# Reordering the projection phase into twelve slots per token group, with the next group's first two transposes pulled forward and the weight-quantisation chunks spread over the slots

A Trainium2 kernel in raw Bass, reviewed for correctness before it was run.

## The reference

~~~python
import numpy as np
import jax
import jax.numpy as jnp
def _softmax(x, axis=-1):
    return jax.nn.softmax(x, axis=axis)
def _gelu(x):
    return jax.nn.gelu(x, approximate=True)
def _silu(x):
    return jax.nn.silu(x)
def _sigmoid(x):
    return jax.nn.sigmoid(x)
def _layernorm(x, axis=-1, eps=1e-05):
    m = jnp.mean(x, axis=axis, keepdims=True)
    v = jnp.var(x, axis=axis, keepdims=True)
    return (x - m) / jnp.sqrt(v + eps)
def _scatter_add(tgt, idx, src, axis=0):
    return tgt.at[idx].add(src)
def _segment_sum(src, seg, n):
    return jax.ops.segment_sum(src, seg, n)
kernel_name = 'mk_prb_d1_jaxref_r4_321df6'
def setup_inputs(seed: int=0):
    np.random.seed(seed)
    _w = jnp.asarray
    def _L0_attn_setup():
        import jax, jax.numpy as jnp
        import numpy as np
        NUM_HEADS = 16
        ROPE_BASE = 10000.0
        def _rotate_half(x):
            half = x.shape[-1] // 2
            x1, x2 = (x[..., :half], x[..., half:])
            return jnp.concatenate((-x2, x1), axis=-1)
        def _rope_cos_sin(seq_len, dim, dtype):
            inv_freq = 1.0 / ROPE_BASE ** (jnp.arange(0, dim, 2, dtype=jnp.float32) / dim)
            t = jnp.arange(seq_len, dtype=jnp.float32)
            freqs = jnp.einsum('i,j->ij', t, inv_freq)
            emb = jnp.concatenate((freqs, freqs), axis=-1)
            return (emb.astype(dtype), None)
        key = jax.random.key(seed)
        k1, k2, k3 = jax.random.split(key, 3)
        B, S, D = (4, 256, 512)
        return {'hidden_states': jax.random.normal(k1, (B, S, D), dtype=jnp.float32), 'w_qkv': jax.random.normal(k2, (3 * D, D), dtype=jnp.float32) * 0.02, 'b_qkv': jax.random.normal(k3, (3 * D,), dtype=jnp.float32) * 0.02}
    _L0_attn_in = _L0_attn_setup()
    def _L0_ffn_setup():
        import jax, jax.numpy as jnp
        import numpy as np
        GROUP_SIZE = 64
        def ternary_quant(w_fp32, g=GROUP_SIZE):
            w = w_fp32.astype(jnp.bfloat16)
            w_g = w.reshape(-1, g)
            scale = jnp.clip(jnp.mean(jnp.abs(w_g), axis=-1, keepdims=True), 1e-08, None)
            q = jnp.clip(jnp.round(w_g / scale), -1, 1)
            w_hat = (q * scale).reshape(w.shape)
            return w + jax.lax.stop_gradient(w_hat - w)
        def rms_norm(x):
            eps = jnp.finfo(x.dtype).eps.astype(jnp.float32)
            xf = x.astype(jnp.float32)
            inv = jax.lax.rsqrt(jnp.mean(xf * xf, axis=-1, keepdims=True) + eps)
            return (xf * inv).astype(x.dtype)
        key = jax.random.key(seed)
        k1, k2, k3 = jax.random.split(key, 3)
        B, S, D = (2, 512, 512)
        H = 4 * D
        x = jax.random.normal(k1, (B, S, D), dtype=jnp.float32).astype(jnp.bfloat16)
        w_gate_up = jax.random.normal(k2, (2 * H, D), dtype=jnp.float32) * 0.02
        w_proj = jax.random.normal(k3, (D, H), dtype=jnp.float32) * 0.02
        return {'x': x, 'w_gate_up': w_gate_up, 'w_proj': w_proj}
    _L0_ffn_in = _L0_ffn_setup()
    _d = {'L0_attn_hidden_states': _L0_attn_in['hidden_states'], 'L0_attn_w_qkv': _L0_attn_in['w_qkv'], 'L0_attn_b_qkv': _L0_attn_in['b_qkv'], 'L0_ffn_w_gate_up': _L0_ffn_in['w_gate_up'], 'L0_ffn_w_proj': _L0_ffn_in['w_proj']}
    _x0 = _d['L0_attn_hidden_states']
    _d['L0_attn_hidden_states'] = jax.random.normal(jax.random.fold_in(jax.random.key(seed), 1), (1, 4096, 512), dtype=_x0.dtype)
    del _x0
    return _d
def reference(L0_attn_hidden_states, L0_attn_w_qkv, L0_attn_b_qkv, L0_ffn_w_gate_up, L0_ffn_w_proj):
    def _L0_attn_ref(hidden_states, w_qkv, b_qkv):
        import jax, jax.numpy as jnp
        import numpy as np
        NUM_HEADS = 16
        ROPE_BASE = 10000.0
        def _rotate_half(x):
            half = x.shape[-1] // 2
            x1, x2 = (x[..., :half], x[..., half:])
            return jnp.concatenate((-x2, x1), axis=-1)
        def _rope_cos_sin(seq_len, dim, dtype):
            inv_freq = 1.0 / ROPE_BASE ** (jnp.arange(0, dim, 2, dtype=jnp.float32) / dim)
            t = jnp.arange(seq_len, dtype=jnp.float32)
            freqs = jnp.einsum('i,j->ij', t, inv_freq)
            emb = jnp.concatenate((freqs, freqs), axis=-1)
            return (emb.astype(dtype), None)
        B, S, D = hidden_states.shape
        H = NUM_HEADS
        hd = D // H
        qkv = jnp.einsum('bsd,ed->bse', hidden_states, w_qkv) + b_qkv
        qkv = qkv.reshape(B, S, H, 3 * hd)
        q = jnp.transpose(qkv[..., :hd], (0, 2, 1, 3))
        k = jnp.transpose(qkv[..., hd:2 * hd], (0, 2, 1, 3))
        v = jnp.transpose(qkv[..., 2 * hd:], (0, 2, 1, 3))
        emb, _ = _rope_cos_sin(S, hd, hidden_states.dtype)
        cos = jnp.cos(emb)[None, None, :, :]
        sin = jnp.sin(emb)[None, None, :, :]
        q = q * cos + _rotate_half(q) * sin
        k = k * cos + _rotate_half(k) * sin
        norm = jnp.sqrt(jnp.asarray(hd, dtype=jnp.float32)).astype(q.dtype)
        scores = jnp.einsum('bhqd,bhkd->bhqk', q, k) / norm
        causal = jnp.tril(jnp.ones((S, S), dtype=bool))[None, None]
        mask_value = jnp.finfo(scores.dtype).min
        scores = jnp.where(causal, scores, mask_value)
        attn = jax.nn.softmax(scores, axis=-1)
        out = jnp.einsum('bhqk,bhkd->bhqd', attn, v)
        return jnp.transpose(out, (0, 2, 1, 3)).reshape(B, S, D)
    def _L0_ffn_ref(x, w_gate_up, w_proj):
        import jax, jax.numpy as jnp
        import numpy as np
        GROUP_SIZE = 64
        def ternary_quant(w_fp32, g=GROUP_SIZE):
            w = w_fp32.astype(jnp.bfloat16)
            w_g = w.reshape(-1, g)
            scale = jnp.clip(jnp.mean(jnp.abs(w_g), axis=-1, keepdims=True), 1e-08, None)
            q = jnp.clip(jnp.round(w_g / scale), -1, 1)
            w_hat = (q * scale).reshape(w.shape)
            return w + jax.lax.stop_gradient(w_hat - w)
        def rms_norm(x):
            eps = jnp.finfo(x.dtype).eps.astype(jnp.float32)
            xf = x.astype(jnp.float32)
            inv = jax.lax.rsqrt(jnp.mean(xf * xf, axis=-1, keepdims=True) + eps)
            return (xf * inv).astype(x.dtype)
        wq_gu = ternary_quant(w_gate_up)
        gu = jnp.einsum('bsd,hd->bsh', x, wq_gu)
        gate, up = jnp.split(gu, 2, axis=-1)
        h = jax.nn.silu(gate) * up
        hn = rms_norm(h)
        wq_p = ternary_quant(w_proj)
        return jnp.einsum('bsh,dh->bsd', hn, wq_p)
    x = L0_attn_hidden_states
    xn = _layernorm(x, axis=-1)
    x = x + _L0_attn_ref(xn, L0_attn_w_qkv, L0_attn_b_qkv) + _L0_ffn_ref(xn, L0_ffn_w_gate_up, L0_ffn_w_proj)
    return x
_drawn_inputs = setup_inputs
def setup_inputs(seed=0):
    import zlib
    import numpy as np
    out = dict(_drawn_inputs(seed))
    spreads = {}
    factors = {'L0_attn_w_qkv': 2.983, 'L0_attn_b_qkv': 3.284}
    for name, (base, spread) in spreads.items():
        noise = np.random.default_rng([zlib.crc32(name.encode()), seed]).standard_normal(out[name].shape)
        drawn = base * np.exp(spread * noise) if base else spread * noise
        out[name] = jnp.asarray(drawn.astype(out[name].dtype))
    for name, factor in factors.items():
        out[name] = (out[name] * factor).astype(out[name].dtype)
    return out
~~~

## The kernel before

This version passed the check below.

Parts that the change does not touch are left out, as marked.

~~~python
from contextlib import ExitStack
import numpy as np
import concourse.bass as bass
from concourse import mybir
ALU = mybir.AluOpType
ACT = mybir.ActivationFunctionType
AX = mybir.AxisListType
F32 = mybir.dt.float32
F32R = mybir.dt.float32r
BF16 = mybir.dt.bfloat16
P = 128
T = 4096
D = 512
HEADS = 16
HD = D // HEADS
HID = 4 * D
G = 512
NG = T // G
TPG = G // P
NT = T // P
KT = D // P
HT = HID // P
QKT = 2 * D // P
QUANT = 2 * HID * KT * P // P + HT * D
QC = QUANT // G
QPG = QC // NG
QGROUP = 64
GU_COLS = 2 * HT * KT * P
DMA = 16
MASKED = -1.0e30
SCALE = 1.0 / float(np.sqrt(np.float32(HD)))
LN_EPS = 1e-5
RMS_EPS = float(np.finfo(np.float32).eps)
ROT = [(i + HD // 2) % HD for i in range(HD)]
def declare(nc):
    dram = lambda name, shape, dt: nc.dram_tensor(name, shape, dt, kind="Internal").ap()
# ... lines 37 to 54 left out
def constants(nc, ctx, K):
    sb = lambda name, shape, dt: ctx.enter_context(nc.sbuf_tensor(name, shape, dt))
# ... lines 57 to 65 left out
    K["const_step"] = ctx.enter_context(nc.semaphore("const_step"))
    K["const_ready"] = ctx.enter_context(nc.semaphore("const_ready"))
# ... lines 68 to 95 left out
def project(nc, K, S, x, w_qkv, b_qk, b_v, rope, w_mlp):
    ctx = ExitStack()
    with ctx:
        sb = lambda name, shape, dt: ctx.enter_context(nc.sbuf_tensor(name, shape, dt))
        ps = lambda name, shape, dt: ctx.enter_context(nc.psum_tensor(name, shape, dt))
        sem = lambda name: ctx.enter_context(nc.semaphore(name))
        w_hi = sb("w_hi", [P, KT, 3 * D], F32R)
        w_lo = sb("w_lo", [P, KT, 3 * D], F32R)
        xg = [sb(f"xg{b}", [P, TPG, D], F32) for b in range(2)]
        stats = sb("stats", [P, TPG, 6], F32)
        mv = sb("mv", [P, TPG, 2], F32)
        ve = sb("ve", [P, TPG], F32)
        sd = sb("sd", [P, TPG], F32)
        r1 = sb("r1", [P, TPG], F32)
        r2 = sb("r2", [P, TPG], F32)
        r3 = sb("r3", [P, TPG], F32)
        rstd = sb("rstd", [P, TPG], F32)
        x_hi = [sb(f"x_hi{b}", [P, KT, G], F32R) for b in range(2)]
        x_lo = [sb(f"x_lo{b}", [P, KT, G], F32R) for b in range(2)]
        bqk = sb("bqk", [P, QKT], F32)
        bv = sb("bv", [P, D], F32)
        cs = [sb(f"cs{b}", [P, 2, G], F32) for b in range(2)]
        vt = [sb(f"vt{b}", [P, D], F32) for b in range(2)]
        e32 = [sb(f"e32_{b}", [P, G], F32) for b in range(2)]
        rot = [sb(f"rot{b}", [P, G], F32) for b in range(2)]
        ec = [sb(f"ec{b}", [P, G], F32) for b in range(2)]
        es = [sb(f"es{b}", [P, G], F32) for b in range(2)]
        er = [sb(f"er{b}", [P, G], F32) for b in range(2)]
        e_hi = [sb(f"e_hi{b}", [P, G], F32R) for b in range(2)]
        e_lo = [sb(f"e_lo{b}", [P, G], F32R) for b in range(2)]
        wq = [sb(f"wq{b}", [P, QPG * G], F32) for b in range(2)]
        wqo = sb("wqo", [P, QPG * G], F32R)
        wb = [sb(f"wb{b}", [P, G], BF16) for b in range(3)]
        wa = [sb(f"wa{b}", [P, G], BF16) for b in range(3)]
        wg = [sb(f"wg{b}", [P, G], BF16) for b in range(3)]
        wm = [sb(f"wm{b}", [P, G], BF16) for b in range(3)]
        wd = [sb(f"wd{b}", [P, G], BF16) for b in range(3)]
        wo = [sb(f"wo{b}", [P, G], BF16) for b in range(3)]
        wc = sb("wc", [P, G], BF16)
        wk = sb("wk", [P, G], BF16)
        wks = sb("wks", [P, G], BF16)
        wh = sb("wh", [P, G], BF16)
        tr = [ps(f"tr{b}", [P, KT, P], F32) for b in range(2)]
        pj = [ps(f"pj{b}", [P, G], F32) for b in range(3)]
        qs = [ps(f"qs{b}", [P, G], F32) for b in range(2)]
        wqkv_loaded, wqkv_hi, wqkv_split = sem("wqkv_loaded"), sem("wqkv_hi"), sem("wqkv_split")
        bias_loaded = sem("bias_loaded")
        x_loaded = [sem(f"x_loaded{b}") for b in range(2)]
        cs_loaded = [sem(f"cs_loaded{b}") for b in range(2)]
        wq_loaded = [sem(f"wq_loaded{b}") for b in range(2)]
        var_ready, sd_ready, xn_ready = sem("var_ready"), sem("sd_ready"), sem("xn_ready")
        tr_ready, xhi_ready = sem("tr_ready"), sem("xhi_ready")
        xlo_ready = sem("xlo_ready")
        v_ready, v_read = sem("v_ready"), sem("v_read")
        v_stored = [sem(f"v_stored{b}") for b in range(2)]
        e_stored = [sem(f"e_stored{b}") for b in range(2)]
        xn_stored = [sem(f"xn_stored{b}") for b in range(2)]
        e_ready = sem("e_ready")
        e32_ready = sem("e32_ready")
        rot_ready = sem("rot_ready")
        rope_parts = sem("rope_parts")
        er_ready = sem("er_ready")
        ehi_ready = sem("ehi_ready")
        elo_ready = sem("elo_ready")
        wa_ready = sem("wa_ready")
        qsum_ready = sem("qsum_ready")
        wm_ready = sem("wm_ready")
        wd_ready = sem("wd_ready")
        wo_ready = sem("wo_ready")
        wqo_ready = sem("wqo_ready")
        wqo_stored = sem("wqo_stored")
        dve_step = sem("dve_step")
        gate = sem("gate")
        block = ctx.enter_context(nc.Block())
        cols = QPG * G
        WQ_CHUNKS = KT * 3 * D // cols
        w_hi_flat = w_hi[:, :, :].rearrange("p k n -> p (k n)")
        w_lo_flat = w_lo[:, :, :].rearrange("p k n -> p (k n)")
        assert WQ_CHUNKS <= 2 and QPG % 3 == 0 and (TPG + QKT) % 3 == 0
        @block.sync
        def _(sp):
            for s in v_stored:
                sp.sem_inc(s, DMA)
            for s in e_stored + xn_stored:
                sp.sem_inc(s, 2 * DMA)
            sp.sem_inc(wqo_stored, DMA)
            sp.dma_start(xg[0][:, :, :], x[0]).then_inc(x_loaded[0], DMA)
            for c in range(WQ_CHUNKS):
                sp.dma_start(wq[c][:, :], w_qkv[:, c * cols:(c + 1) * cols]).then_inc(wqkv_loaded, DMA)
            sp.dma_start(bqk[:, :], b_qk).then_inc(bias_loaded, DMA)
            sp.dma_start(bv[:, :], b_v.broadcast_to([P, D])).then_inc(bias_loaded, DMA)
            sp.dma_start(cs[0][:, :, :], rope[0]).then_inc(cs_loaded[0], DMA)
            sp.wait_ge(wqkv_split, WQ_CHUNKS)
            sp.dma_start(wq[0][:, :], w_mlp[0]).then_inc(wq_loaded[0], DMA)
            with sp.Fori(0, NG // 2) as i:
                for b in range(2):
                    g = 2 * i + b
                    nxt = (2 * i + b + 1) % NG
                    sp.wait_ge(wa_ready, QPG * g + 1)
                    sp.dma_start(wq[1 - b][:, :], w_mlp[nxt]).then_inc(wq_loaded[1 - b], DMA)
                    sp.wait_ge(tr_ready, TPG * g + 1)
                    sp.dma_start(xg[1 - b][:, :, :], x[nxt]).then_inc(x_loaded[1 - b], DMA)
                    sp.wait_ge(rope_parts, QKT * g + 2)
                    sp.dma_start(cs[1 - b][:, :, :], rope[nxt]).then_inc(cs_loaded[1 - b], DMA)
                    for t in range(TPG):
                        sp.wait_ge(v_read, TPG * g + t + 1)
                        sp.dma_start(S["v"][:, :, TPG * g + t, :].rearrange("h p d -> p h d"),
                                     vt[t % 2][:, :].rearrange("p (h d) -> p h d", d=HD)).then_inc(v_stored[t % 2], DMA)
                    sp.wait_ge(xlo_ready, TPG * (g + 1) + 2)
                    sp.dma_start(S["xn"][g, 0], x_hi[b][:, :, :].bitcast(F32)).then_inc(xn_stored[b], DMA)
                    sp.dma_start(S["xn"][g, 1], x_lo[b][:, :, :].bitcast(F32)).then_inc(xn_stored[b], DMA)
                    for e in range(QKT):
                        qk, hq = e // (QKT // 2), e % (QKT // 2)
                        sp.wait_ge(elo_ready, QKT * g + e + 3)
                        for part, src in ((0, e_hi), (1, e_lo)):
                            dst = S["qk"][qk, part, 4 * hq:4 * hq + 4].rearrange("h d t -> (h d) t")
                            sp.dma_start(dst[:, bass.ds(g * G, G)], src[e % 2][:, :].bitcast(F32)).then_inc(e_stored[e % 2], DMA)
                    sp.wait_ge(wqo_ready, QPG * (g + 1) + 3)
                    sp.dma_start(S["wt"][g], wqo[:, :].bitcast(F32)).then_inc(wqo_stored, DMA)
            for b in range(2):
                sp.wait_ge(v_stored[b], (1 + NT // 2) * DMA)
                sp.wait_ge(xn_stored[b], (2 + NG) * DMA)
                sp.wait_ge(e_stored[b], (2 + NG * QKT) * DMA)
            sp.wait_ge(wqo_stored, (1 + NG) * DMA)
            sp.wait_ge(x_loaded[0], (1 + NG // 2) * DMA)
            sp.wait_ge(cs_loaded[0], (1 + NG // 2) * DMA)
            sp.wait_ge(wq_loaded[0], (1 + NG // 2) * DMA)
        def norm_stats(dve, own, b):
            for t in range(TPG):
                last = dve.bn_stats(stats[:, t, :], xg[b][:, t, :])
            own.step(last)
            dve.sem_inc(gate, 1)
            for t in range(TPG):
                last = dve.bn_aggr(mv[:, t, :], stats[:, t, :])
            own.step(last)
            dve.tensor_scalar(ve[:, :], mv[:, :, 1], LN_EPS, None, ALU.add).then_inc(var_ready, 1)
        def norm_apply(dve, own, b):
            own.step(dve.reciprocal(r1[:, :], sd[:, :]))
            own.step(dve.tensor_tensor(r2[:, :], r1[:, :], ve[:, :], ALU.mult))
            own.step(dve.scalar_tensor_tensor(out=r3[:, :], in0=r2[:, :], scalar=1.0, in1=sd[:, :],
                                              op0=ALU.mult, op1=ALU.add))
            own.step(dve.tensor_scalar(r1[:, :], r3[:, :], 0.5, None, ALU.mult))
            own.step(dve.reciprocal(rstd[:, :], r1[:, :]))
            for t in range(TPG):
                last = dve.tensor_scalar(xg[b][:, t, :], xg[b][:, t, :], mv[:, t, 0:1], rstd[:, t:t + 1],
                                         ALU.subtract, ALU.mult)
            last.then_inc(xn_ready, 1)
        def v_bias(dve, g, t):
            dve.wait_ge(v_ready, TPG * g + t + 1)
            dve.wait_ge(v_stored[t % 2], (TPG // 2 * g + t // 2 + 1) * DMA)
            dve.tensor_tensor(vt[t % 2][:, :], pj[t % 3][:, :], bv[:, :], ALU.add).then_inc(v_read, 1)
        def ternary(dve, own, g, k):
            j = k % 3
            dve.wait_ge(wm_ready, QPG * g + k + 3)
            own.step(dve.tensor_scalar(wc[:, :], wm[j][:, :], 1e-8, None, ALU.max))
            own.step(dve.scalar_tensor_tensor(out=wk[:, :], in0=wc[:, :], scalar=257.0 / 512.0,
                                              in1=wa[j][:, :], op0=ALU.mult, op1=ALU.is_lt))
            own.step(dve.tensor_tensor(wks[:, :], wk[:, :], wc[:, :], ALU.mult))
            own.step(dve.tensor_tensor(wh[:, :], wks[:, :], wg[j][:, :], ALU.mult))
            dve.tensor_tensor(wd[j][:, :], wh[:, :], wb[j][:, :], ALU.subtract).then_inc(wd_ready, 1)
        NORM_STEPS = 2 + 5
        GROUP_STEPS = NORM_STEPS + 4 * QPG
        @block.vector
        def _(dve):
            dve.sem_inc(xlo_ready, 2)
            dve.sem_inc(er_ready, 2)
            dve.sem_inc(elo_ready, 2)
            own = Own(dve, dve_step)
            dve.wait_ge(x_loaded[0], DMA)
            norm_stats(dve, own, 0)
            dve.wait_ge(sd_ready, 1)
            norm_apply(dve, own, 0)
            for c in range(WQ_CHUNKS):
                dve.wait_ge(wqkv_hi, c + 1)
                sl = slice(c * cols, (c + 1) * cols)
                dve.tensor_tensor(w_lo_flat[:, sl], wq[c][:, :], w_hi_flat[:, sl].bitcast(F32),
                                  ALU.subtract).then_inc(wqkv_split, 1)
            dve.wait_ge(bias_loaded, 2 * DMA)
            with dve.Fori(0, NG // 2) as i:
                own = Own(dve, dve_step, i * (2 * GROUP_STEPS) + NORM_STEPS)
                for b in range(2):
                    g = 2 * i + b
                    for t in range(TPG):
                        dve.wait_ge(xhi_ready, TPG * g + t + 1)
                        dve.tensor_tensor(x_lo[b][:, :, t * P:(t + 1) * P], tr[t % 2][:, :, :],
                                          x_hi[b][:, :, t * P:(t + 1) * P].bitcast(F32),
                                          ALU.subtract).then_inc(xlo_ready, 1)
                        if t >= 1:
                            v_bias(dve, g, t - 1)
                    v_bias(dve, g, TPG - 1)
                    for e in range(QKT + 2):
                        if e < QKT:
                            dve.wait_ge(e32_ready, QKT * (g + 1) + e + 1)
                            dve.sem_inc(gate, 1)
                            dve.stream_shuffle(rot[e % 2][:, :], e32[e % 2][:, :], ROT).then_inc(rot_ready, 1)
                        if 1 <= e <= QKT:
                            dve.wait_ge(rope_parts, QKT * g + e + 2)
                            dve.wait_ge(elo_ready, QKT * g + e)
                            dve.tensor_tensor(er[(e - 1) % 2][:, :], ec[(e - 1) % 2][:, :], es[(e - 1) % 2][:, :],
                                              ALU.add).then_inc(er_ready, 1)
                        if e >= 2:
                            dve.wait_ge(ehi_ready, QKT * g + e - 1)
                            dve.tensor_tensor(e_lo[e % 2][:, :], er[e % 2][:, :], e_hi[e % 2][:, :].bitcast(F32),
                                              ALU.subtract).then_inc(elo_ready, 1)
                        if 1 <= e <= QPG:
                            ternary(dve, own, g, e - 1)
                        if e == 4:
                            dve.wait_ge(x_loaded[1 - b], DMA * (i + 1 + b))
                            norm_stats(dve, own, 1 - b)
                        if e == 6:
                            dve.wait_ge(sd_ready, g + 2)
                            norm_apply(dve, own, 1 - b)
                assert own.n == 2 * GROUP_STEPS
        @block.scalar
        def _(act):
            act.sem_inc(e32_ready, QKT)
            act.sem_inc(wa_ready, 1)
            act.sem_inc(wm_ready, 2)
            act.sem_inc(wqo_ready, 3)
            act.wait_ge(var_ready, 1)
            act.activation(sd[:, :], ve[:, :], ACT.Sqrt).then_inc(sd_ready, 1)
            for c in range(WQ_CHUNKS):
                act.wait_ge(wqkv_loaded, WQ_CHUNKS * DMA)
                act.activation(w_hi_flat[:, c * cols:(c + 1) * cols], wq[c][:, :], ACT.Copy).then_inc(wqkv_hi, 1)
            act.wait_ge(bias_loaded, 2 * DMA)
            with act.Fori(0, NG // 2) as i:
                for b in range(2):
                    g = 2 * i + b
                    act.wait_ge(xn_stored[b], (2 * i + 2) * DMA)
                    for t in range(TPG):
                        act.wait_ge(tr_ready, TPG * g + t + 2)
                        act.activation(x_hi[b][:, :, t * P:(t + 1) * P], tr[t % 2][:, :, :],
                                       ACT.Copy).then_inc(xhi_ready, 1)
                    for e in range(QKT + 1):
                        if e < QPG:
                            k, j = e, e % 3
                            if k == 0:
                                act.wait_ge(wq_loaded[b], (i + 1) * DMA)
                            act.wait_ge(wo_ready, QPG * g + k + 1)
                            src = wq[b][:, k * G:(k + 1) * G]
                            act.activation(wb[j][:, :], src, ACT.Copy)
                            act.activation(wg[j][:, :], src, ACT.Sign)
                            act.activation(wa[j][:, :], src, ACT.Abs).then_inc(wa_ready, 1)
                        if e < QKT:
                            act.wait_ge(e_ready, QKT * g + e + 1)
                            act.wait_ge(rope_parts, QKT * g + e + 1)
                            act.activation(e32[e % 2][:, :], pj[(TPG + e) % 3][:, :], ACT.Identity,
                                           bias=bqk[:, e:e + 1]).then_inc(e32_ready, 1)
                        if e >= 1:
                            act.wait_ge(er_ready, QKT * g + e + 2)
                            act.wait_ge(e_stored[(e - 1) % 2], (QKT * g + (e - 1) // 2 * 2 + 2) * DMA)
                            act.activation(e_hi[(e - 1) % 2][:, :], er[(e - 1) % 2][:, :],
                                           ACT.Copy).then_inc(ehi_ready, 1)
                        if 1 <= e <= QPG:
                            act.wait_ge(qsum_ready, QPG * g + e)
                            act.activation(wm[(e - 1) % 3][:, :], qs[(e - 1) % 2][:, :], ACT.Copy,
                                           scale=1.0 / QGROUP).then_inc(wm_ready, 1)
                        if e >= 3:
                            k = e - 3
                            if k == 0:
                                act.wait_ge(wqo_stored, (g + 1) * DMA)
                            act.wait_ge(wo_ready, QPG * g + k + 4)
                            act.activation(wqo[:, k * G:(k + 1) * G], wo[k % 3][:, :],
                                           ACT.Copy).then_inc(wqo_ready, 1)
                        if e == 5:
                            act.wait_ge(var_ready, g + 2)
                            act.activation(sd[:, :], ve[:, :], ACT.Sqrt).then_inc(sd_ready, 1)
        @block.gpsimd
        def _(pool):
            pool.sem_inc(rope_parts, 2)
            pool.sem_inc(wo_ready, 3)
            with pool.Fori(0, NG // 2) as i:
                for b in range(2):
                    g = 2 * i + b
                    for e in range(QKT):
                        if e == 0:
                            pool.wait_ge(cs_loaded[b], (i + 1) * DMA)
                        pool.wait_ge(e32_ready, QKT * (g + 1) + e + 1)
                        pool.wait_ge(er_ready, QKT * g + e + 1)
                        pool.tensor_tensor(ec[e % 2][:, :], e32[e % 2][:, :], cs[b][:, 0, :], ALU.mult)
                        pool.wait_ge(rot_ready, QKT * g + e + 1)
                        pool.tensor_tensor(es[e % 2][:, :], rot[e % 2][:, :], cs[b][:, 1, :],
                                           ALU.mult).then_inc(rope_parts, 1)
                        if e >= 2:
                            k = e - 2
                            pool.wait_ge(wd_ready, QPG * g + k + 1)
                            pool.wait_ge(wqo_ready, QPG * g + k + 1)
                            pool.tensor_tensor(wo[k % 3][:, :], wb[k % 3][:, :], wd[k % 3][:, :],
                                               ALU.add).then_inc(wo_ready, 1)
        @block.tensor
        def _(pe):
            pe.sem_inc(tr_ready, 1)
            pe.wait_ge(wqkv_split, WQ_CHUNKS)
            def transposes(g, b, t):
                if t == 0:
                    pe.wait_ge(xn_ready, g + 1)
                pe.wait_ge(xlo_ready, TPG * g + t + 1)
                for k in range(KT):
                    last = pe.transpose(tr[t % 2][:, k, :], xg[b][:, t, k * P:(k + 1) * P], K["ident"][:, :])
                last.then_inc(tr_ready, 1)
            def v_tile(g, b, t):
                pe.wait_ge(xlo_ready, TPG * g + t + 3)
                if t < 3:
                    pe.wait_ge(e32_ready, QKT * g + QKT - 3 + t + 1)
                else:
                    pe.wait_ge(v_read, TPG * g + t - 2)
                tok = slice(t * P, (t + 1) * P)
                out = pj[t % 3][:, :]
                for k in range(KT):
                    wv = slice(2 * D, 3 * D)
                    pe.matmul(out, x_hi[b][:, k, tok], w_hi[:, k, wv], start=(k == 0), stop=False)
                    pe.matmul(out, x_hi[b][:, k, tok], w_lo[:, k, wv], start=False, stop=False)
                    last = pe.matmul(out, x_lo[b][:, k, tok], w_hi[:, k, wv], start=False, stop=(k == KT - 1))
                last.then_inc(v_ready, 1)
            with pe.Fori(0, NG // 2) as i:
                for b in range(2):
                    g = 2 * i + b
                    transposes(g, b, 0)
                    transposes(g, b, 1)
                    v_tile(g, b, 0)
                    transposes(g, b, 2)
                    v_tile(g, b, 1)
                    transposes(g, b, 3)
                    v_tile(g, b, 2)
                    v_tile(g, b, 3)
                    for e in range(QKT):
                        if e < 3:
                            pe.wait_ge(v_read, TPG * g + e + 2)
                        else:
                            pe.wait_ge(e32_ready, QKT * (g + 1) + e - 2)
                        out, rows = pj[(TPG + e) % 3][:, :], slice(e * P, (e + 1) * P)
                        for k in range(KT):
                            pe.matmul(out, w_hi[:, k, rows], x_hi[b][:, k, :], start=(k == 0), stop=False)
                            pe.matmul(out, w_hi[:, k, rows], x_lo[b][:, k, :], start=False, stop=False)
                            last = pe.matmul(out, w_lo[:, k, rows], x_hi[b][:, k, :], start=False, stop=(k == KT - 1))
                        last.then_inc(e_ready, 1)
                        if e < QPG:
                            pe.wait_ge(wa_ready, QPG * g + e + 2)
                            pe.wait_ge(wm_ready, QPG * g + e + 1)
                            pe.matmul(qs[e % 2][:, :], K["block1"][:, :], wa[e % 3][:, :], start=True,
                                      stop=True).then_inc(qsum_ready, 1)
def mlp(nc, K, S, x):
    ctx = ExitStack()
    with ctx:
        sb = lambda name, shape, dt: ctx.enter_context(nc.sbuf_tensor(name, shape, dt))
        ps = lambda name, shape, dt: ctx.enter_context(nc.psum_tensor(name, shape, dt))
        sem = lambda name: ctx.enter_context(nc.semaphore(name))
        wt = sb("wt", [P, QUANT], F32R)
        x_hi = sb("m_x_hi", [P, KT, G], F32R)
        x_lo = sb("m_x_lo", [P, KT, G], F32R)
        h_hi = sb("h_hi", [P, HT, G], F32R)
        h_lo = sb("h_lo", [P, HT, G], F32R)
        sg = [sb(f"sg{b}", [P, G], F32) for b in range(2)]
        hf = [sb(f"hf{b}", [P, G], F32) for b in range(2)]
        sq = [sb(f"sq{b}", [P, G], F32) for b in range(2)]
# ... lines 451 to 453 left out
        ms = sb("ms", [P, TPG], F32)
        sd = sb("m_sd", [P, TPG], F32)
        r1 = sb("m_r1", [P, TPG], F32)
        r2 = sb("m_r2", [P, TPG], F32)
# ... lines 458 to 475 left out
        block = ctx.enter_context(nc.Block())
        cols = QPG * G
        @block.sync
        def _(sp):
            for s in y_stored:
                sp.sem_inc(s, DMA)
            sp.dma_start(x_hi[:, :, :].bitcast(F32), S["xn"][0, 0]).then_inc(xn_loaded, DMA)
            sp.dma_start(x_lo[:, :, :].bitcast(F32), S["xn"][0, 1]).then_inc(xn_loaded, DMA)
            for c in range(NG):
                sp.dma_start(wt[:, c * cols:(c + 1) * cols].bitcast(F32), S["wt"][c]).then_inc(wt_loaded[c], DMA)
            with sp.Fori(0, NG) as g:
                sp.wait_ge(y_ready, TPG * g + 2)
                sp.dma_start(xr[:, :, :], x[g]).then_inc(xr_loaded, DMA)
                sp.wait_ge(gu_ready, 2 * HT * (g + 1))
                nxt = (g + 1) % NG
                sp.dma_start(x_hi[:, :, :].bitcast(F32), S["xn"][nxt, 0]).then_inc(xn_loaded, DMA)
                sp.dma_start(x_lo[:, :, :].bitcast(F32), S["xn"][nxt, 1]).then_inc(xn_loaded, DMA)
                for t in range(TPG):
                    sp.wait_ge(y_ready, TPG * g + t + 3)
# ... lines 495 to 500 left out
        def _(pe):
            pe.sem_inc(ss_ready, 1)
            def group(g, first):
                for j in range(HT):
                    for u in range(2):
                        at = (2 * j + u) * KT * P
                        if j == 0 and u == 0:
                            pe.wait_ge(xn_loaded, 2 * DMA * (g + 1))
                        if first and at % cols < KT * P:
                            pe.wait_ge(wt_loaded[(at + KT * P - 1) // cols], DMA)
                        pe.wait_ge(hf_ready, HT * g + j + 1)
                        out = gu[2 * (j % 2) + u][:, :]
# ... lines 513 to 517 left out
                for t in range(TPG):
                    tok = slice(t * P, (t + 1) * P)
                    pe.wait_ge(y_ready, TPG * g + t + 1)
                    for j in range(HT):
                        at = GU_COLS + j * D
                        if first and t == 0 and (j == 0 or at % cols < D):
                            pe.wait_ge(wt_loaded[at // cols], DMA)
                        if t == 0:
                            pe.wait_ge(hl_ready, HT * g + j + 3)
# ... lines 527 to 540 left out
        def _(act):
            act.sem_inc(sq_ready, 2)
            with act.Fori(0, NG) as g:
                for j in range(HT + 1):
# ... lines 545 to 548 left out
                    if j >= 1:
                        act.wait_ge(hf_ready, HT * g + j + 2)
                        act.activation(h_hi[:, j - 1, :], hf[(j - 1) % 2][:, :], ACT.Copy).then_inc(hh_ready, 1)
                        act.wait_ge(sqa_step, HT * g + j)
                        act.activation(sq[(j - 1) % 2][:, :], hf[(j - 1) % 2][:, :],
                                       ACT.Square).then_inc(sq_ready, 1)
                act.wait_ge(ms_ready, g + 1)
                act.activation(sd[:, :], ms[:, :], ACT.Sqrt).then_inc(msd_ready, 1)
        @block.gpsimd
        def _(pool):
            pool.sem_inc(sqa_step, 2)
            with pool.Fori(0, NG) as g:
                for j in range(HT):
# ... lines 562 to 566 left out
                    else:
                        pool.wait_ge(sqa_step, HT * g + j + 2)
                        pool.tensor_tensor(sqa[:, :], sqa[:, :], sq[j % 2][:, :], ALU.add).then_inc(sqa_step, 1)
        DVE_STEPS = 5
        @block.vector
        def _(dve):
# ... lines 573 to 575 left out
            with dve.Fori(0, NG) as g:
                own = Own(dve, dve_step, DVE_STEPS * g)
                for j in range(HT + 1):
                    if j < HT:
# ... lines 580 to 583 left out
                        dve.tensor_tensor(hf[j % 2][:, :], sg[j % 2][:, :], gu[2 * (j % 2) + 1][:, :],
                                          ALU.mult).then_inc(hf_ready, 1)
                    if j >= 1:
                        dve.wait_ge(hh_ready, HT * g + j)
                        dve.tensor_tensor(h_lo[:, j - 1, :], hf[(j - 1) % 2][:, :], h_hi[:, j - 1, :].bitcast(F32),
                                          ALU.subtract).then_inc(hl_ready, 1)
                dve.wait_ge(ss_ready, g + 2)
                dve.tensor_scalar(ms[:, :], pss[:, :], 1.0 / HID, RMS_EPS, ALU.mult, ALU.add).then_inc(ms_ready, 1)
                dve.wait_ge(msd_ready, g + 1)
                own.step(dve.reciprocal(r1[:, :], sd[:, :]))
# ... lines 594 to 599 left out
                for t in range(TPG):
                    dve.wait_ge(pr_ready, TPG * g + t + 1)
                    dve.wait_ge(y_stored[t % 2], (TPG // 2 * g + t // 2 + 1) * DMA)
                    dve.scalar_tensor_tensor(out=yt[t % 2][:, :], in0=pr[t % 2][:, :], scalar=inv[:, t:t + 1],
                                             in1=xr[:, t, :], op0=ALU.mult, op1=ALU.add).then_inc(y_ready, 1)
def attend(nc, K, S, out):
    QUADS = NG * (NG + 1) // 2
    MAXES = TPG * QUADS
    PER_QUAD = MAXES // QUADS
    LEAD = 12
    AHEAD = LEAD * PER_QUAD
    RING = 6
    BANKS = 2
    MX_BANKS = 3
    BY_PE = {0: (0,), 3: (2,), 4: (2,), 5: (2, 4), 6: (2, 4), 7: (2, 4, 7)}
    COPY_AT = 2
    NEGATE_STEPS = 5
    FOLD_LAG = 2
    ROWS = 3 * HD
    MROWS = 3
    LOADS = 7 * DMA
    LAST_HEAD_GROUPS = 4
# ... lines 622 to 657 left out
    with ctx:
        sb = lambda name, shape, dt: ctx.enter_context(nc.sbuf_tensor(name, shape, dt))
        ps = lambda name, shape, dt: ctx.enter_context(nc.psum_tensor(name, shape, dt))
        sem = lambda name: ctx.enter_context(nc.semaphore(name))
# ... lines 662 to 708 left out
        def _(sp):
            def load_qkv(b, h):
                for rows, part in ((0, 0), (1, 0), (2, 1)):
                    sp.dma_start(qst[b][rows * HD:(rows + 1) * HD, :].bitcast(F32), S["qk"][0, part, h]).then_inc(qkv_loaded[b], DMA)
                for rows, part in ((0, 0), (1, 1), (2, 0)):
                    sp.dma_start(kst[b][rows * HD:(rows + 1) * HD, :].bitcast(F32), S["qk"][1, part, h]).then_inc(qkv_loaded[b], DMA)
                sp.dma_start(vh[b][:, :, :], S["v"][h]).then_inc(qkv_loaded[b], DMA)
            sp.sem_inc(out_stored[1], DMA)
# ... lines 717 to 737 left out
        def _(pe):
# ... lines 739 to 783 left out
            def add_exps(i, n, r, b, quad):
# ... lines 785 to 789 left out
                if q == BY_PE[g][-1]:
                    last.then_inc(sums_done, 1)
            def values(n, r, b, quad, gg):
                g, q = quad
                pe.wait_ge(p_ready, TPG * (n + 1))
# ... lines 795 to 820 left out
            for c in range(AHEAD):
# ... lines 822 to 824 left out
                if waiting and (c == waiting[0][0] or c == AHEAD - 1):
# ... lines 826 to 828 left out
                    turn_maxima(g, g)
            assert not waiting
            for j in range(TPG):
                scores(j, j, 0, (0, 0), j, 0)
# ... lines 833 to 872 left out
        def _(act):
            act.sem_inc(o_copied, 1)
            act.sem_inc(sums_copied, 1)
            def rows(gg, b, g):
                act.wait_ge(nmt_ready, gg + 1)
                act.activation(qst[b][ROWS:ROWS + MROWS, g * G:(g + 1) * G], misc[0:MROWS, :], ACT.Copy).then_inc(qrow_ready, 1)
            def exps(i, n, r, quad, blocks):
                for j in blocks:
# ... lines 881 to 885 left out
                    act.activation(pt[r % RING][:, j, w], st[(TPG * r + j) % BANKS][:, w], ACT.Exp,
                                   scale=SCALE).then_inc(p_ready, 1)
            def copies(i, n):
                b, (g, q) = n // QUADS, quads[n % QUADS]
                gg = 2 * NG * i + b * NG + g
                if g in BY_PE and q == BY_PE[g][-1]:
                    act.wait_ge(sums_done, nth(summed_groups, i, b, g) + 1)
                    act.wait_ge(fold_done, gg + 1)
                    act.activation(lt[g % 2][:, :], sums[:, :], ACT.Copy).then_inc(sums_copied, 1)
                if q == g:
                    act.wait_ge(pv_done, 2 * QUADS * i + n + 1 + RING)
                    act.wait_ge(fold_done, gg + 1)
                    act.activation(ot[g % 2][:, :], pv[:, :], ACT.Copy).then_inc(o_copied, 1)
            def unload_fold(gg):
                act.wait_ge(fold_done, gg + 3)
                act.wait_ge(turn_done, gg + 1)
                act.activation(folds[:, :], misc[:, 0:2 * P], ACT.Copy).then_inc(folded_ready, 1)
            for g in range(LAST_HEAD_GROUPS):
                rows(g, 0, g)
# ... lines 905 to 922 left out
        def _(dve):
# ... lines 924 to 953 left out
            def add_output(own, i, b, g):
# ... lines 955 to 962 left out
                y = yh[b][:, TPG * g:TPG * (g + 1), :]
                dve.tensor_tensor(y, y, quot[:, :, :], ALU.add).then_inc(fold_read, 1)
                if g == NG - 1:
                    dve.wait_ge(fold_read, gg + 2)
# ... lines 967 to 988 left out
        def _(pool):
# ... lines 990 to 993 left out
            pool.sem_inc(acc_ready, 1)
            def add(own, out, a, b):
                own.step(pool.tensor_tensor(out, a, b, ALU.add))
            def adds(quad):
# ... lines 998 to 1000 left out
            with pool.Fori(0, HEADS // 2) as i:
                group0, quad0 = 2 * NG * i, 2 * QUADS * i
                own = Own(pool, pool_step, steps * i)
                for n in range(2 * QUADS):
# ... lines 1005 to 1023 left out
                    if q == g and g in pooled_groups:
                        pool.wait_ge(fold_done, gg + 1)
                        pool.tensor_tensor(accs[g % 2][:, :], a[:, 0, :], a[:, 1, :], ALU.add).then_inc(acc_ready, 1)
                assert own.n == steps
def _rope_tables():
# ... lines 1029 to 1033 left out
    rows = np.tile(both, (1, 1, P // HD))
    return np.ascontiguousarray(rows.reshape(2, NG, G, P).transpose(1, 3, 0, 2)).astype(np.float32)
def build(nc, x, w_qkv, b_qk, b_v, w_mlp, rope, out):
    S = declare(nc)
    K = {}
# ... lines 1039 to 1045 left out
def kernel(L0_attn_hidden_states, L0_attn_w_qkv, L0_attn_b_qkv, L0_ffn_w_gate_up, L0_ffn_w_proj):
# ... lines 1047 to 1059 left out
    args = [nc.dram_tensor(n, a.shape, mybir.dt.from_np(a.dtype), kind="ExternalInput").ap() for n, a in arrays.items()]
    out = nc.dram_tensor("out", (T, D), F32, kind="ExternalOutput").ap()
# ... lines 1062 to 1065 left out
~~~

## The change

The change gives the four compute engines in `project` one twelve-slot schedule per group: four value tiles, then eight query/key row tiles. Quantisation chunks are placed by `CHUNK_AT` so that they also fill the value slots. The first two transposes of group g+1 and their high/low split are issued at the end of group g, with a prologue for group 0, so the tensor engine need not wait at a group's start. Semaphore thresholds keep their old meaning, and the repeated steps move into helpers.

~~~diff
--- before.py
+++ after.py
@@ -171,8 +171,12 @@
         WQ_CHUNKS = KT * 3 * D // cols
         w_hi_flat = w_hi[:, :, :].rearrange("p k n -> p (k n)")
         w_lo_flat = w_lo[:, :, :].rearrange("p k n -> p (k n)")
         assert WQ_CHUNKS <= 2 and QPG % 3 == 0 and (TPG + QKT) % 3 == 0
+        SLOTS = TPG + QKT
+        CHUNK_AT = {0: 0, 2: 1, 3: 2, 5: 3, 7: 4, 9: 5}
+        STATS_AT, ROOT_AT, APPLY_AT = 5, 6, 7
+        assert sorted(CHUNK_AT.values()) == list(range(QPG))
         @block.sync
         def _(sp):
             for s in v_stored:
                 sp.sem_inc(s, DMA)
@@ -239,8 +243,20 @@
             for t in range(TPG):
                 last = dve.tensor_scalar(xg[b][:, t, :], xg[b][:, t, :], mv[:, t, 0:1], rstd[:, t:t + 1],
                                          ALU.subtract, ALU.mult)
             last.then_inc(xn_ready, 1)
+        def x_low(dve, g, b, t):
+            dve.wait_ge(xhi_ready, TPG * g + t + 1)
+            dve.tensor_tensor(x_lo[b][:, :, t * P:(t + 1) * P], tr[t % 2][:, :, :],
+                              x_hi[b][:, :, t * P:(t + 1) * P].bitcast(F32), ALU.subtract).then_inc(xlo_ready, 1)
+        def rows_sum(dve, g, e):
+            dve.wait_ge(rope_parts, QKT * g + e + 3)
+            dve.wait_ge(elo_ready, QKT * g + e + 1)
+            dve.tensor_tensor(er[e % 2][:, :], ec[e % 2][:, :], es[e % 2][:, :], ALU.add).then_inc(er_ready, 1)
+        def rows_lo(dve, g, e):
+            dve.wait_ge(ehi_ready, QKT * g + e + 1)
+            dve.tensor_tensor(e_lo[e % 2][:, :], er[e % 2][:, :], e_hi[e % 2][:, :].bitcast(F32),
+                              ALU.subtract).then_inc(elo_ready, 1)
         def v_bias(dve, g, t):
             dve.wait_ge(v_ready, TPG * g + t + 1)
             dve.wait_ge(v_stored[t % 2], (TPG // 2 * g + t // 2 + 1) * DMA)
             dve.tensor_tensor(vt[t % 2][:, :], pj[t % 3][:, :], bv[:, :], ALU.add).then_inc(v_read, 1)
@@ -270,43 +286,54 @@
                 sl = slice(c * cols, (c + 1) * cols)
                 dve.tensor_tensor(w_lo_flat[:, sl], wq[c][:, :], w_hi_flat[:, sl].bitcast(F32),
                                   ALU.subtract).then_inc(wqkv_split, 1)
             dve.wait_ge(bias_loaded, 2 * DMA)
+            for t in range(2):
+                x_low(dve, 0, 0, t)
             with dve.Fori(0, NG // 2) as i:
                 own = Own(dve, dve_step, i * (2 * GROUP_STEPS) + NORM_STEPS)
                 for b in range(2):
                     g = 2 * i + b
-                    for t in range(TPG):
-                        dve.wait_ge(xhi_ready, TPG * g + t + 1)
-                        dve.tensor_tensor(x_lo[b][:, :, t * P:(t + 1) * P], tr[t % 2][:, :, :],
-                                          x_hi[b][:, :, t * P:(t + 1) * P].bitcast(F32),
-                                          ALU.subtract).then_inc(xlo_ready, 1)
-                        if t >= 1:
-                            v_bias(dve, g, t - 1)
-                    v_bias(dve, g, TPG - 1)
-                    for e in range(QKT + 2):
-                        if e < QKT:
+                    for s in range(SLOTS):
+                        e = s - TPG
+                        if e >= 2:
+                            rows_lo(dve, g, e - 2)
+                        if s - 1 in CHUNK_AT:
+                            ternary(dve, own, g, CHUNK_AT[s - 1])
+                        if s in (1, 2):
+                            x_low(dve, g, b, s + 1)
+                        if s == STATS_AT:
+                            dve.wait_ge(x_loaded[1 - b], DMA * (i + 1 + b))
+                            norm_stats(dve, own, 1 - b)
+                        if s == APPLY_AT:
+                            dve.wait_ge(sd_ready, g + 2)
+                            norm_apply(dve, own, 1 - b)
+                        if 1 <= s <= TPG:
+                            v_bias(dve, g, s - 1)
+                        if e >= 1:
+                            rows_sum(dve, g, e - 1)
+                        if e >= 0:
                             dve.wait_ge(e32_ready, QKT * (g + 1) + e + 1)
                             dve.sem_inc(gate, 1)
                             dve.stream_shuffle(rot[e % 2][:, :], e32[e % 2][:, :], ROT).then_inc(rot_ready, 1)
-                        if 1 <= e <= QKT:
-                            dve.wait_ge(rope_parts, QKT * g + e + 2)
-                            dve.wait_ge(elo_ready, QKT * g + e)
-                            dve.tensor_tensor(er[(e - 1) % 2][:, :], ec[(e - 1) % 2][:, :], es[(e - 1) % 2][:, :],
-                                              ALU.add).then_inc(er_ready, 1)
-                        if e >= 2:
-                            dve.wait_ge(ehi_ready, QKT * g + e - 1)
-                            dve.tensor_tensor(e_lo[e % 2][:, :], er[e % 2][:, :], e_hi[e % 2][:, :].bitcast(F32),
-                                              ALU.subtract).then_inc(elo_ready, 1)
-                        if 1 <= e <= QPG:
-                            ternary(dve, own, g, e - 1)
-                        if e == 4:
-                            dve.wait_ge(x_loaded[1 - b], DMA * (i + 1 + b))
-                            norm_stats(dve, own, 1 - b)
-                        if e == 6:
-                            dve.wait_ge(sd_ready, g + 2)
-                            norm_apply(dve, own, 1 - b)
+                    for t in range(2):
+                        x_low(dve, g + 1, 1 - b, t)
+                    rows_lo(dve, g, QKT - 2)
+                    rows_sum(dve, g, QKT - 1)
+                    rows_lo(dve, g, QKT - 1)
                 assert own.n == 2 * GROUP_STEPS
+        def x_high(act, g, b, t):
+            act.wait_ge(tr_ready, TPG * g + t + 2)
+            act.activation(x_hi[b][:, :, t * P:(t + 1) * P], tr[t % 2][:, :, :], ACT.Copy).then_inc(xhi_ready, 1)
+        def rows_hi(act, g, e):
+            act.wait_ge(er_ready, QKT * g + e + 3)
+            act.wait_ge(e_stored[e % 2], (QKT * g + e // 2 * 2 + 2) * DMA)
+            act.activation(e_hi[e % 2][:, :], er[e % 2][:, :], ACT.Copy).then_inc(ehi_ready, 1)
+        def widen(act, g, k):
+            if k == 0:
+                act.wait_ge(wqo_stored, (g + 1) * DMA)
+            act.wait_ge(wo_ready, QPG * g + k + 4)
+            act.activation(wqo[:, k * G:(k + 1) * G], wo[k % 3][:, :], ACT.Copy).then_inc(wqo_ready, 1)
         @block.scalar
         def _(act):
             act.sem_inc(e32_ready, QKT)
             act.sem_inc(wa_ready, 1)
@@ -317,68 +344,72 @@
             for c in range(WQ_CHUNKS):
                 act.wait_ge(wqkv_loaded, WQ_CHUNKS * DMA)
                 act.activation(w_hi_flat[:, c * cols:(c + 1) * cols], wq[c][:, :], ACT.Copy).then_inc(wqkv_hi, 1)
             act.wait_ge(bias_loaded, 2 * DMA)
+            for t in range(2):
+                x_high(act, 0, 0, t)
             with act.Fori(0, NG // 2) as i:
                 for b in range(2):
                     g = 2 * i + b
-                    act.wait_ge(xn_stored[b], (2 * i + 2) * DMA)
-                    for t in range(TPG):
-                        act.wait_ge(tr_ready, TPG * g + t + 2)
-                        act.activation(x_hi[b][:, :, t * P:(t + 1) * P], tr[t % 2][:, :, :],
-                                       ACT.Copy).then_inc(xhi_ready, 1)
-                    for e in range(QKT + 1):
-                        if e < QPG:
-                            k, j = e, e % 3
+                    for s in range(SLOTS):
+                        e = s - TPG
+                        if s - 1 in CHUNK_AT:
+                            k = CHUNK_AT[s - 1]
+                            act.wait_ge(qsum_ready, QPG * g + k + 1)
+                            act.activation(wm[k % 3][:, :], qs[k % 2][:, :], ACT.Copy,
+                                           scale=1.0 / QGROUP).then_inc(wm_ready, 1)
+                        if s in (1, 2):
+                            x_high(act, g, b, s + 1)
+                        if s in CHUNK_AT:
+                            k = CHUNK_AT[s]
+                            j = k % 3
                             if k == 0:
                                 act.wait_ge(wq_loaded[b], (i + 1) * DMA)
                             act.wait_ge(wo_ready, QPG * g + k + 1)
                             src = wq[b][:, k * G:(k + 1) * G]
                             act.activation(wb[j][:, :], src, ACT.Copy)
                             act.activation(wg[j][:, :], src, ACT.Sign)
                             act.activation(wa[j][:, :], src, ACT.Abs).then_inc(wa_ready, 1)
-                        if e < QKT:
+                        if s - 3 in CHUNK_AT:
+                            widen(act, g, CHUNK_AT[s - 3])
+                        if s == ROOT_AT:
+                            act.wait_ge(var_ready, g + 2)
+                            act.activation(sd[:, :], ve[:, :], ACT.Sqrt).then_inc(sd_ready, 1)
+                        if e >= 0:
                             act.wait_ge(e_ready, QKT * g + e + 1)
                             act.wait_ge(rope_parts, QKT * g + e + 1)
                             act.activation(e32[e % 2][:, :], pj[(TPG + e) % 3][:, :], ACT.Identity,
                                            bias=bqk[:, e:e + 1]).then_inc(e32_ready, 1)
                         if e >= 1:
-                            act.wait_ge(er_ready, QKT * g + e + 2)
-                            act.wait_ge(e_stored[(e - 1) % 2], (QKT * g + (e - 1) // 2 * 2 + 2) * DMA)
-                            act.activation(e_hi[(e - 1) % 2][:, :], er[(e - 1) % 2][:, :],
-                                           ACT.Copy).then_inc(ehi_ready, 1)
-                        if 1 <= e <= QPG:
-                            act.wait_ge(qsum_ready, QPG * g + e)
-                            act.activation(wm[(e - 1) % 3][:, :], qs[(e - 1) % 2][:, :], ACT.Copy,
-                                           scale=1.0 / QGROUP).then_inc(wm_ready, 1)
-                        if e >= 3:
-                            k = e - 3
-                            if k == 0:
-                                act.wait_ge(wqo_stored, (g + 1) * DMA)
-                            act.wait_ge(wo_ready, QPG * g + k + 4)
-                            act.activation(wqo[:, k * G:(k + 1) * G], wo[k % 3][:, :],
-                                           ACT.Copy).then_inc(wqo_ready, 1)
-                        if e == 5:
-                            act.wait_ge(var_ready, g + 2)
-                            act.activation(sd[:, :], ve[:, :], ACT.Sqrt).then_inc(sd_ready, 1)
+                            rows_hi(act, g, e - 1)
+                    for t in range(2):
+                        if t == 0:
+                            act.wait_ge(xn_stored[1 - b], (2 * (i + b) + 2) * DMA)
+                        x_high(act, g + 1, 1 - b, t)
+                    for k in range(QPG):
+                        if list(CHUNK_AT)[k] + 3 >= SLOTS:
+                            widen(act, g, k)
+                    rows_hi(act, g, QKT - 1)
         @block.gpsimd
         def _(pool):
             pool.sem_inc(rope_parts, 2)
             pool.sem_inc(wo_ready, 3)
             with pool.Fori(0, NG // 2) as i:
                 for b in range(2):
                     g = 2 * i + b
-                    for e in range(QKT):
+                    for s in range(SLOTS):
+                        e = s - TPG
                         if e == 0:
                             pool.wait_ge(cs_loaded[b], (i + 1) * DMA)
-                        pool.wait_ge(e32_ready, QKT * (g + 1) + e + 1)
-                        pool.wait_ge(er_ready, QKT * g + e + 1)
-                        pool.tensor_tensor(ec[e % 2][:, :], e32[e % 2][:, :], cs[b][:, 0, :], ALU.mult)
-                        pool.wait_ge(rot_ready, QKT * g + e + 1)
-                        pool.tensor_tensor(es[e % 2][:, :], rot[e % 2][:, :], cs[b][:, 1, :],
-                                           ALU.mult).then_inc(rope_parts, 1)
-                        if e >= 2:
-                            k = e - 2
+                        if e >= 0:
+                            pool.wait_ge(e32_ready, QKT * (g + 1) + e + 1)
+                            pool.wait_ge(er_ready, QKT * g + e + 1)
+                            pool.tensor_tensor(ec[e % 2][:, :], e32[e % 2][:, :], cs[b][:, 0, :], ALU.mult)
+                            pool.wait_ge(rot_ready, QKT * g + e + 1)
+                            pool.tensor_tensor(es[e % 2][:, :], rot[e % 2][:, :], cs[b][:, 1, :],
+                                               ALU.mult).then_inc(rope_parts, 1)
+                        if s - 2 in CHUNK_AT:
+                            k = CHUNK_AT[s - 2]
                             pool.wait_ge(wd_ready, QPG * g + k + 1)
                             pool.wait_ge(wqo_ready, QPG * g + k + 1)
                             pool.tensor_tensor(wo[k % 3][:, :], wb[k % 3][:, :], wd[k % 3][:, :],
                                                ALU.add).then_inc(wo_ready, 1)
@@ -406,34 +437,39 @@
                     pe.matmul(out, x_hi[b][:, k, tok], w_hi[:, k, wv], start=(k == 0), stop=False)
                     pe.matmul(out, x_hi[b][:, k, tok], w_lo[:, k, wv], start=False, stop=False)
                     last = pe.matmul(out, x_lo[b][:, k, tok], w_hi[:, k, wv], start=False, stop=(k == KT - 1))
                 last.then_inc(v_ready, 1)
+            def rows(g, b, e):
+                if e < 3:
+                    pe.wait_ge(v_read, TPG * g + e + 2)
+                else:
+                    pe.wait_ge(e32_ready, QKT * (g + 1) + e - 2)
+                out, cols = pj[(TPG + e) % 3][:, :], slice(e * P, (e + 1) * P)
+                for k in range(KT):
+                    pe.matmul(out, w_hi[:, k, cols], x_hi[b][:, k, :], start=(k == 0), stop=False)
+                    pe.matmul(out, w_hi[:, k, cols], x_lo[b][:, k, :], start=False, stop=False)
+                    last = pe.matmul(out, w_lo[:, k, cols], x_hi[b][:, k, :], start=False, stop=(k == KT - 1))
+                last.then_inc(e_ready, 1)
+            for t in range(2):
+                transposes(0, 0, t)
             with pe.Fori(0, NG // 2) as i:
                 for b in range(2):
                     g = 2 * i + b
-                    transposes(g, b, 0)
-                    transposes(g, b, 1)
-                    v_tile(g, b, 0)
-                    transposes(g, b, 2)
-                    v_tile(g, b, 1)
-                    transposes(g, b, 3)
-                    v_tile(g, b, 2)
-                    v_tile(g, b, 3)
-                    for e in range(QKT):
-                        if e < 3:
-                            pe.wait_ge(v_read, TPG * g + e + 2)
+                    for s in range(SLOTS):
+                        if s < TPG:
+                            v_tile(g, b, s)
+                            if s < 2:
+                                transposes(g, b, s + 2)
                         else:
-                            pe.wait_ge(e32_ready, QKT * (g + 1) + e - 2)
-                        out, rows = pj[(TPG + e) % 3][:, :], slice(e * P, (e + 1) * P)
-                        for k in range(KT):
-                            pe.matmul(out, w_hi[:, k, rows], x_hi[b][:, k, :], start=(k == 0), stop=False)
-                            pe.matmul(out, w_hi[:, k, rows], x_lo[b][:, k, :], start=False, stop=False)
-                            last = pe.matmul(out, w_lo[:, k, rows], x_hi[b][:, k, :], start=False, stop=(k == KT - 1))
-                        last.then_inc(e_ready, 1)
-                        if e < QPG:
-                            pe.wait_ge(wa_ready, QPG * g + e + 2)
-                            pe.wait_ge(wm_ready, QPG * g + e + 1)
-                            pe.matmul(qs[e % 2][:, :], K["block1"][:, :], wa[e % 3][:, :], start=True,
+                            if s == SLOTS - 1:
+                                for t in range(2):
+                                    transposes(g + 1, 1 - b, t)
+                            rows(g, b, s - TPG)
+                        if s in CHUNK_AT:
+                            k = CHUNK_AT[s]
+                            pe.wait_ge(wa_ready, QPG * g + k + 2)
+                            pe.wait_ge(wm_ready, QPG * g + k + 1)
+                            pe.matmul(qs[k % 2][:, :], K["block1"][:, :], wa[k % 3][:, :], start=True,
                                       stop=True).then_inc(qsum_ready, 1)
 def mlp(nc, K, S, x):
     ctx = ExitStack()
     with ctx:
~~~

## The check

The check is the build for the chip, then a run in the instruction-level simulator with its race detector on. The run must end, and the outputs must be finite and agree with the reference within bounds. The ways it can end:

A. it passes
B. a data race: two accesses to the same memory (SBUF, PSUM or DRAM) that nothing orders, a PSUM bank conflict among them
C. a semaphore race: a wait that different increments can meet, or an increment or clear that is not ordered with a wait and can change what the wait sees
D. deadlock or hang: instructions wait on each other for ever, whether the build finds the cycle, the simulator stops, or the run times out
E. NaN or inf turns up in an output or on the way
F. wrong values: finite, but they differ from the reference by more than the check allows
G. a read of memory that was never written or still holds another tile's data, or an access out of bounds
H. the build refuses the kernel: no space, an operand or instruction that the hardware rules do not allow, or a check of the builder such as low-precision accumulation
I. the chip stops the program with an error

## The review, before the run

Constants: NG=8, TPG=4, QKT=8, QPG=6, SLOTS=12. Chunks 0 to 5 sit at slots 0, 2, 3, 5, 7, 9.

**Group boundary (least trusted).** Transposes still run in order 0:0, 0:1, 0:2, …, so `tr_ready`, `xhi_ready` and `xlo_ready` keep their numbering.
- `transposes(g + 1, 1 - b, 0)` waits for `xlo_ready` 4g+5. With the initial 2, that means `x_low(g,2)` is done, the last reader of `tr[0]`. Tile 1 waits for 4g+6, which covers `x_low(g,3)` and `tr[1]`.
- `x_high(g+1)` overwrites `x_hi[1-b]`, last used by group g-1. The stores are covered by `(2 * (i + b) + 2) * DMA`: b=0 gives 2i+2 and b=1 gives 2(i+1)+2, both equal to the initial 2 plus two per earlier store. The matmul readers are covered because ACT already waited on every `e_ready` of g-1.
- `x_lo[1-b]` is ordered behind the same wait through `xhi_ready`.
- `rows(g, b, 7)` runs beside this but reads `x_hi[b]` and `x_lo[b]`.

**Last trip, g=7.** The surplus transposes need `xn_ready` 9; one prologue plus eight norms give 9. `x_loaded[0]` must reach 5·16, and SP issues 1+4 loads. `xn_stored[0]` must reach 10·16, and four store pairs plus the initial 2 give 10. The surplus `x_low` precedes `rows_lo(7)`, which SP waits for, so nothing is left running.

**xg reuse.** SP reloads `xg[1-b]` after `tr_ready` 4g+1, which means all transposes of g-1. Early transposes of g read the other buffer.

**Rope chain.** The helpers are the old thresholds shifted: `rows_sum(e)` uses 8g+e+3 and 8g+e+1, `rows_lo` 8g+e+1, `rows_hi` 8g+e+3. `shuffle(e)` now follows `rows_sum(e-1)`, which waits for product e-1, so `rot[e%2]` is free. `er`, `ec`, `es`, `e_hi` and `e_lo` each keep their wait for item e-2.

**Quantisation buffers.** ACT's chunk k waits for `wo_ready` 6g+k+1, so add k-3 is done. That implies the ternary step and the sum matmul of k-3 are done too. This frees `wb`, `wg`, `wa`, `wm` and `wd` modulo 3. `qs[k%2]` waits for `wm` k-2. Widening runs at slots 3, 5, 6, 8, 10; chunk 5 (9+3=12) falls into the tail loop. All six happen, in order, before SP needs 6(g+1)+3.

**PSUM.** `tr`, `pj` and `qs` use 2+3+2 banks. `pj` waits are unchanged: value tiles 0, 1, 2 follow row tiles 5, 6, 7 of g-1. The early transposes use `tr`, never the bank of an open `pj` group.

**Deadlock.** Walking the slots finds every dependency in an earlier slot, or earlier within the same one.
- Slot 0: PE issues `transposes(g,2)` before the sum that needs ACT chunk 0.
- Slot 5: ACT's `widen(1)` needs Pool's slot-4 add, which needs shuffle 0 and `e32(0)`, both slot 4.
- Slot 6: `widen(2)` needs Pool slot 5 and DVE slot 5. The root needs the slot-5 statistics, and DVE applies it at slot 7.
- Tail: ACT's `widen(5)` needs Pool slot 11, which needs DVE's shuffle 7 at slot 11. DVE's `rows_sum(7)` needs only products and `rows_lo(5)`. `rows_hi(7)` and `rows_lo(7)` close it.
- SP's e stores feed `rows_hi` two items later, and the value stores ahead of them finish by slot 4.

**Prologue.** PE waits for `wqkv_split`, then transposes; ACT and DVE reach their `x_high` and `x_low` after producing that split. There is no cycle.

**DVE self-ordering.** Own steps per group are 7+24=31, so the assert holds. Same-engine dependent reads are still behind `own.step` or a cross-engine wait, as the Trainium skill's VectorE page requires.

**Semaphore ambiguity.** Each DMA wait asks for the full total of issued transfers. The next transfer on that semaphore depends on the waiter.

**Numerics, names, space.** Operands, dtypes, chunk offsets and accumulation order are unchanged. The local `cols` in `rows` shadows only inside that helper. No allocation changes.

Chances: A 89%, B 4%, C 2%, D 2%, E 0.5%, F 1%, G 0.5%, H 0.8%, I 0.2%.
Forecast: A

## The result

The version passed the check.

## Which parts matter

Each of these was run through the same check:

- the change without its part at lines 345 to 380 (from `act.wait_ge(er_ready, QKT * g + e + 2)`) of the kernel before: deadlocked ("DeadlockException: Deadlock detected! / simulate(): machine quiescent with 8 timeline(s) still parked — deadlock: /   core 0 I-1279: parked on SemWait { wait: SyncWait { sync_type: semaphore, id: 137, ant_name: Some("wo_ready"), wait_mode: sem_ge_reg, wait_value: None, wait_reg: Some("Activation_tmp_1276") }, receive_overhead_ns: 8 }")
- the change without its part at lines 410 to 435 (from `with pe.Fori(0, NG // 2) as i:`) of the kernel before: deadlocked ("DeadlockException: Deadlock detected! / simulate(): machine quiescent with 7 timeline(s) still parked — deadlock: /   core 0 I-1246: parked on SemWait { wait: SyncWait { sync_type: semaphore, id: 134, ant_name: Some("qsum_ready"), wait_mode: sem_ge_reg, wait_value: None, wait_reg: Some("Activation_tmp_1239") }, receive_overhead_ns: 8 }")

## Why

The change keeps the semaphore thresholds and alters the order in which each of the four compute engines reaches them. It holds because the slots and tails of the four compute engines are ordered so that no wait's producer is queued, directly or through another engine, behind that wait. The two runs with a part left out bear this out.

**Tensor loop left as before.** The message parks on `qsum_ready` with an Activation register. It names no trip; the count below is for group 0.
- ACT in slot 1 waits for `qsum_ready` 1. Its `x_high(act, g, b, s + 1)` for tile 2 stands after that wait.
- The old PE order issues its first sum after row tile 0, which stands after `v_tile(g, b, 2)`. That tile waits for `xlo_ready` 5, and the initial 2 plus tiles 0 and 1 give 4.
- DVE in slot 1 stands at `ternary` for chunk 0, waiting for `wm_ready` 3, ahead of its `x_low` for tile 2. ACT makes that increment after the `qsum_ready` wait.

So ACT waits for PE, PE for DVE, and DVE for ACT. In the passing version PE issues `v_tile` 0, the tile-2 transpose and then chunk 0's sum, all within slot 0.

**Rest of ACT's loop and Pool's loop left as before.** The message parks on `wo_ready`, again with an Activation register.
- ACT's new `if s - 3 in CHUNK_AT:` runs `widen` for chunk 0 in slot 3 and needs `wo_ready` 4; the initial value is 3. Its first `e32` write comes in slot 4, after that wait.
- The old Pool loop makes its first add after product 2, and product 0 already waits for `e32_ready` 9, where the initial value is 8.

ACT waits for Pool's add, and Pool waits for an ACT write that stands later. The new `if s - 2 in CHUNK_AT:` puts that add in slot 2, ahead of any product.

**Group tail.** DVE runs `x_low(dve, g + 1, 1 - b, t)` before `rows_sum(dve, g, QKT - 1)`. ACT runs both `x_high` calls before `rows_hi(act, g, QKT - 1)`. If ACT's tail put `rows_hi` first, it would wait for a sum that DVE makes only after an `x_low`, which waits for the `x_high` behind it: a deadlock (not run).

**Split buffers across groups.** `act.wait_ge(xn_stored[1 - b], (2 * (i + b) + 2) * DMA)` covers every earlier store from the buffer about to be overwritten. For b=1, group 2i+2 overwrites `x_hi[0]` after i+1 store pairs, so 2(i+1)+2 is needed. Leaving out `+ b` would leave the store of group 2i out of this wait (not run). `x_low` inherits the order through `xhi_ready`. The older matmul readers are behind ACT's `e_ready` waits.

**Transposes pulled forward.** Tiles keep their order, so the counts keep their meaning. `xlo_ready` 4g+5 and 4g+6 mean that tiles 2 and 3 of group g have left `tr[0]` and `tr[1]`.

**Surplus work after the last group.** The early transposes issued in group 7 need `xn_ready` 9: one norm before the loop plus eight inside. The last of those norms needs `x_loaded[0]` 5·16, which SP's one plus four loads supply. Only the surplus `x_high` and `x_low` read their result, and none of these waits is short.

Not settled: the DVE part was not left out separately, no run isolates the tail or the `xn_stored` threshold, and no timing is shown, so any gain in speed is unknown.

## On a chip

Nothing shown says that the run models increments at a high rate: the Trainium skill's VectorE page lists a trn2 bug in which high-rate increments from one engine can deadlock another, and advises spacing dense on-completion increments from several engines; this phase has four compute engines incrementing in each group. Whether the rate here reaches that point, and whether the new order is faster, rests on nothing shown.

## The review in hindsight

The forecast was right. The step that decided it was the walk over slots under "Deadlock", above all "Slot 0: PE issues `transposes(g,2)` before the sum that needs ACT chunk 0." and the entries tying `widen` to Pool's add. With the old tensor loop the sum leaves slot 0 and stands behind `v_tile(g, b, 2)`; with the old Pool loop the first add stands behind products. Both runs deadlocked on the semaphores concerned, `qsum_ready` and `wo_ready`, the second by the count above at `widen` for chunk 0 in slot 3, which the review's walk under "Deadlock" did not list.

The boundary count, with `(2 * (i + b) + 2) * DMA` worked out for both values of b, closed the main race suspicion, though no run tests it separately.

One thin place: the tail was walked as correct, but the review did not say that ACT's `x_high` must precede `rows_hi(7)` because DVE's `x_low` precedes `rows_sum(7)`.

## What to carry to other kernels

When in-order streams are rescheduled, unchanged semaphore thresholds do not show that the result is free of deadlock. For each wait that moved or whose producer moved, find the producer, list what stands ahead of it on its own engine, and check that none of it needs, directly or through other engines, something queued behind the wait. Both runs that left part of the old order beside the new one deadlocked, with the old tensor loop in one and the old rest of ACT's loop and Pool's loop in the other, so check the order of every engine against the new schedule, including an engine left unchanged, as SP is here.
